# A change to a kernel

A Trainium2 kernel in raw Bass. Each change is traced through the code before it is run; then its result is given, and at the end why.

## The inputs

From the reference program:

~~~python
kernel_name = 'mk_dlrm_tower_d1_rec_r8_2c91ea'
~~~

The reference program's inputs, by name, type and shape:

~~~text
dense_ctx: float32 [1024, 16]
ids: int32 [1024, 32]
tbl_0: float32 [1250, 16]
tbl_1: float32 [125000, 16]
tbl_2: float32 [1000, 16]
tbl_3: float32 [125000, 16]
tbl_4: float32 [1000, 16]
tbl_5: float32 [12500, 16]
tbl_6: float32 [1250, 16]
tbl_7: float32 [1000, 16]
tbl_8: float32 [1000, 16]
tbl_9: float32 [125000, 16]
tbl_10: float32 [1000, 16]
tbl_11: float32 [1000, 16]
tbl_12: float32 [1250, 16]
tbl_13: float32 [125000, 16]
tbl_14: float32 [1000, 16]
tbl_15: float32 [12500, 16]
tbl_16: float32 [125000, 16]
tbl_17: float32 [1000, 16]
tbl_18: float32 [1250, 16]
tbl_19: float32 [125000, 16]
tbl_20: float32 [12500, 16]
tbl_21: float32 [1000, 16]
tbl_22: float32 [1250, 16]
tbl_23: float32 [12500, 16]
tbl_24: float32 [12500, 16]
tbl_25: float32 [125000, 16]
tbl_26: float32 [1000, 16]
tbl_27: float32 [1000, 16]
tbl_28: float32 [1000, 16]
tbl_29: float32 [1250, 16]
tbl_30: float32 [12500, 16]
tbl_31: float32 [12500, 16]
W_top1: float32 [208, 512]
b_top1: float32 [512]
W_top2: float32 [512, 256]
b_top2: float32 [256]
W_top3: float32 [256, 1]
L0_rec_W0: float32 [32, 32, 64]
L0_rec_W1: float32 [32, 64, 64]
L0_rec_W2: float32 [32, 64, 64]
~~~

## The kernel

This version passes the check below. Parts that the changes do not touch are left out, as marked.

~~~python
import concourse.bass as bass
from concourse import mybir
from contextlib import ExitStack
COPIES = "CCCCDABDABDABDABCDABCDABCDABCD"
LIST_PARTS = ((0, 16, 0, 5, 3, 4), (0, 16, 1, 16, 4, 4), (0, 16, 0, 18, 4, 3), (0, 8, 1, 0, 1, 4), (8, 8, 1, 4, 3, 4))
LAYER0_TILES = (1, 2, 3)
EARLY_TILES = (0, 1, 2, 3, 4)
MATES, FIELDS_LISTED = 104, 32
def across_of(q):
    return field_of(MATES + q % FIELDS_LISTED + 4 * (q // FIELDS_LISTED + 1))
def field_of(copy):
    return 8 * "ABCD".index(COPIES[copy // 8]) + copy % 8
def cin_tower_kernel(nc, dense_t, ids, table, first_row, w_top1, b_top1, w_top2, b_top2, w_top3,
                     w0_in, w0_swapped_in, w0_early_in, w1_in, w2_in, y_out):
    fp32, i32 = mybir.dt.float32, mybir.dt.int32
    ALU, ACT = mybir.AluOpType, mybir.ActivationFunctionType
    P = 128
    _, PERIODS, GATHERS = ids.shape
    FIELDS = len(first_row)
    EMB = table.shape[1]
    HID = w1_in.shape[2]
    CTX, BATCH = dense_t.shape
    TOP1, TOP2 = w_top1.shape[1], w_top2.shape[1]
    BT = BATCH // PERIODS
    HALF = 512
    PART = HALF // 2
    N = 2 * HALF
    DH = EMB // 2
    QUAD = P // FIELDS
    PAIR = 2
    EMBS = 2
    TILES = FIELDS // QUAD
    STEPS = 2 * TILES
    UNITS = 2
    QUADS = TILES // UNITS
    SUBS = 2 * PERIODS
    L0 = len(LAYER0_TILES) + 1
    EARLY = len(EARLY_TILES)
    EARLY_PERIODS = 2
    RING0 = 4
    BLOCKS = P // FIELDS
    SPLITS = 2
    SPLIT = BT // SPLITS
    FIRST_GATHERS = GATHERS // SPLITS
    PIECE = QUAD * SPLIT
    EIGHTS = [(first + e, 2 * half + j // 8 + e, step, times) for j, count, half, first, step, times in LIST_PARTS
              for e in range(count // 8)]
    GROUPS = [(0, 4), (4, 4)]
    FIRST = [(0, 2), (2, 3), (5, 3)]
    BUFFERS = 3
    LISTS = 3
    RING = 5
    YV, FIELD = 96, 96
    LENGTH = 8 * len(COPIES)
    LAST = PERIODS - 1
    FIRST_SLOT = 2
    FIRST_UNITS = ([(1, 0, half, u) for half in range(2) for u in range(UNITS)] +
                   [(2, 0, 0, u) for u in range(UNITS)] +
                   [(1, 1, half, u) for half in range(2) for u in range(UNITS)] +
                   [(2, 0, 1, u) for u in range(UNITS)] +
                   [(2, 1, half, u) for half in range(2) for u in range(UNITS)])
    def streams(j):
        if j == FIRST_SLOT:
            return [(1, j), (1, j + 1)]
        if j == SUBS - 1:
            return [(2, j - 1), (2, j)]
        return [(1, j + 1), (2, j - 1)]
    def slot_of(layer, s):
        return max(s - 1, FIRST_SLOT) if layer == 1 else min(s + 1, SUBS - 1)
    def vector_units(j):
        a, b = streams(j)
        if FIRST_SLOT < j < SUBS - 1:
            a, b = b, a
        if j == FIRST_SLOT + 1:
            return [(*stream, half, u) for half in range(2) for stream in (a, b) for u in range(UNITS)]
        if j == SUBS - 1:
            return [(*stream, half, u) for stream in (a, b) for half in range(2) for u in range(UNITS)]
        return [(*stream, half, u) for half in range(2) for u in range(UNITS) for stream in (a, b)]
    MADE = FIRST_UNITS + [unit for j in range(FIRST_SLOT, SUBS) for unit in vector_units(j)]
    def made(layer, s, half, u):
        return MADE.index((layer, s, half, u)) + 1
    def pairs_of(j, half, u):
        return len(FIRST_UNITS) + 2 * UNITS * (j - FIRST_SLOT) + UNITS * half + u + 1
    def taken(layer, s, half, u):
        if s < FIRST_SLOT:
            return made(layer, s, half, u)
        j = slot_of(layer, s)
        if j < SUBS - 1:
            return pairs_of(j, half, u)
        return pairs_of(j, 0, 0) + made(layer, s, half, u) - made(*vector_units(j)[0])
    SQUARES = L0
    ALONE0 = [t for t in EARLY_TILES if t not in LAYER0_TILES]
    FIELDS_AT = {(FIRST_SLOT, 2): 3}
    SUM0 = {(FIRST_SLOT, 3): [(k, 2) for k in (*range(L0 - 1), SQUARES, L0 - 1)]}
    for q in range(4, PERIODS):
        FIELDS_AT[2 * q - 5, 3] = q
    for q in range(3, PERIODS):
        late = q == 3
        SUM0[2 * q - 2, late] = [(k, q) for k in range(3)]
        SUM0[2 * q - 2, 1 + late] = [(SQUARES, q), (L0 - 1, q)]
    STRETCH = GATHERS // 4
    def stretches(q):
        if q == 1:
            return [(0, GATHERS, 0)]
        if q == 2:
            return [(0, 9, 0), (9, 4, taken(2, 0, 0, 0)), (13, 3, taken(2, 0, 0, 1))]
        if q == 3:
            return [(0, 5, taken(1, 1, 1, 0)), (5, 5, taken(2, 0, 1, 0))]
        return [(0, 5, 0), (5, 5, pairs_of(2, 1, 0)), (10, 6, pairs_of(3, 0, 0))]
    Y_FIRST = 13
    TOWER = [(0, 4), (4, 4), (8, 4), (12, 2), (14, 2)]
    TOWER_AT = {(11, 1): (0, 0), (13, 1): (0, 1), (15, 1): (0, 2), (17, 1): (0, 3),
                (19, 1): (1, 0), (21, 1): (1, 1), (23, 1): (1, 2), (25, 1): (1, 3),
                (27, 1): (2, 0), (27, 3): (2, 1), (29, 0): (2, 2), (30, 0): (2, 3),
                (30, 1): (3, 0), (31, 0): (3, 1)}
    def top1_stages(g):
        return 2 if TOWER[g][1] == 4 else 1
    def stages(g):
        return top1_stages(g) + 2
    def stages_before(g):
        return sum(stages(a) for a in range(g))
    def on_vector(q):
        return q < 2
    def products(q):
        return SPLITS * EARLY if q == 0 else EARLY if on_vector(q) else L0
    def made_before(q, k, vector):
        return sum(on_vector(a) == vector for a in range(q + 1) for b in range(products(a)) if (a, b) < (q, k))
    def place0(q, k):
        return (q * EARLY + k if on_vector(q) else k) % RING0
    def order0(q):
        return [*range(EARLY)] if on_vector(q) else [*range(L0 - 1), SQUARES, L0 - 1]
    STEPS0 = EARLY
    assert STEPS0 == L0 + 1
    def steps_before(q):
        return (q + SPLITS - 1) * STEPS0 if q else 0
    def summed_before(q, k):
        return steps_before(q) + order0(q).index(k)
    def turned_by(q):
        return q + SPLITS
    def slot(q, t):
        return q % BUFFERS * TILES + t
    def wait_for(eng, sem, value):
        if value > 0:
            eng.wait_ge(sem, value)
    with ExitStack() as ctx:
        def sb(name, shape, dt=fp32):
            return ctx.enter_context(nc.sbuf_tensor(name, shape, dt))
        def ps(name, shape):
            return ctx.enter_context(nc.psum_tensor(name, shape, fp32))
        def sem(name):
            return ctx.enter_context(nc.semaphore(name))
        w0 = sb("w0", [P, L0 + 2, HID])
        w1 = sb("w1", [P, STEPS, HID])
        w2 = sb("w2", [P, STEPS, HID])
        t1a = sb("t1a", [P, TOP1])
        t1b_yv = sb("t1b_yv", [P, TOP1])
        t1b, yv = t1b_yv[0:HID + CTX, :], t1b_yv[YV:YV + 1, :]
        t2 = sb("t2", [P, TOP1 // P, TOP2])
        t3 = sb("t3", [P, TOP2 // P])
        b1 = sb("b1", [P, TOP1 // P])
        b2 = sb("b2", [P, TOP2 // P])
        ident = sb("ident", [P, P])
        idx = sb("idx", [P, PERIODS, GATHERS], i32)
        emb = [sb(f"emb{n}", [P, GATHERS * EMB]) for n in range(EMBS)]
        rows = sb("rows", [P, BUFFERS * TILES, N])
        mates = sb("mates", [P, N])
        across = sb("across", [P, N])
        squares = sb("squares", [P, HALF])
        prod0 = sb("prod0", [P, RING0, N])
        prod = sb("prod", [P, RING, QUADS, HALF])
        base, base_first = (prod0[:, 0, n * GATHERS:(n + 1) * GATHERS].bitcast(i32) for n in range(2))
        rows_first = rows[:, 0:TILES, :].rearrange("p t n -> p (t n)").rearrange("p (h t n) -> p h t n", h=SPLITS, n=HALF)
        zin12 = [sb(f"zin12{n}", [P, N]) for n in range(2)]
        zin3 = sb("zin3", [P, N])
        za = sb("za", [P, BATCH])
        zb_field = sb("zb_field", [P, N])
        zb, field = zb_field[0:HID + CTX, :], zb_field[FIELD:FIELD + FIELDS, :]
        zc = [sb(f"zc{n}", [P, BT]) for n in range(2)]
        h1 = sb("h1", [P, TOP1 // P, 4 * BT])
        w3_row, b2_row = mates[:, 0:TOP2], mates[0:1, TOP2:2 * TOP2]
        ones, y_last = mates[0:1, HALF:HALF + P], mates[:, HALF + P:HALF + P + 1]
        last_sums = zin12[0][0:HID, :]
        early_w = h1[:, :, :].rearrange("p m b -> p (m b)").rearrange("p (t k) -> p t k", k=HID)
        w0_swapped, w0_early = early_w[:, 0:L0, :], early_w[:, L0:L0 + 2, :]
        w0_early_swapped = early_w[:, L0 + 2:L0 + 4, :]
        x1 = [ps(f"x1{n}", [P, HALF]) for n in "ab"]
        x2 = [ps(f"x2{n}", [P, HALF]) for n in "ab"]
        acc = [ps(f"acc{n}", [P, HALF]) for n in "ab"]
        acc0 = ps("acc0", [P, HALF])
        spread = ps("spread", [P, HALF])
        tower = spread
        top2_last, y_row = acc[1], x1[1][0:1, 0:P]
        field_dram = nc.dram_tensor("field_dram", [LISTS, LENGTH, N], fp32, kind="Internal").ap()
# ... lines 194 to 201 left out
        s_first = [[sem(f"s_first{h}{t}") for t in range(len(FIRST))] for h in range(SPLITS)]
        s_prod0v, s_prod0p = sem("s_prod0v"), sem("s_prod0p")
        s_prod, s_used = sem("s_prod"), sem("s_used")
        s_l0 = sem("s_l0")
# ... lines 206 to 216 left out
        def tower_cols(g):
            first, count = TOWER[g]
            return slice(first * BT, (first + count) * BT)
        def h2_of(g):
            at = TOWER[-1][1] * BT if g == len(TOWER) - 2 else 0
            return h1[:, 0:TOP2 // P, at:at + TOWER[g][1] * BT]
        def y_of(g):
            at = tower_cols(g).start % TOP1
            return yv[:, at:at + TOWER[g][1] * BT]
        def third(p):
            upper = p % 2 if p < LAST - 1 else LAST - p
            return slice(upper * HID, (upper + 1) * HID)
        def sums_alone(layer, s):
            if s < FIRST_SLOT:
                return acc[1] if (layer, s) == (2, 0) else acc[0]
            return acc0 if s % 2 else acc[1]
        def last_group(g):
            return g == len(TOWER) - 1
        def top1_sums(g, j):
            width = TOWER[g][1] * BT
            return (x1[0], acc[0], *x2)[j][:, 0:width] if last_group(g) else tower[:, j * width:(j + 1) * width]
        def x_of(layer, s):
            if s < FIRST_SLOT:
                return (x1, x2)[s]
            return x2 if (layer, s) == (1, 3) else x1 if layer == 1 or s == SUBS - 1 else x2
        def list_eights(queue, h, odd):
            for first, of, step, times in EIGHTS[odd::2]:
                to = bass.AP(field_dram.tensor, (h * LENGTH + first * 8) * HALF,
                             [[PIECE, FIELDS], [step * 8 * HALF, times], [1, PIECE]])
                part = bass.AP(zb_field[:, :].tensor, FIELD * N + h * HALF + of * PIECE,
                               [[N, FIELDS], [0, times], [1, PIECE]])
                queue.dma_start(to, part).then_inc(s_listed_first[h], 16)
        block = ctx.enter_context(nc.Block())
        @block.sync
        def _(sp):
            def list_fields(q):
                sp.wait_ge(s_field, turned_by(q))
                if q >= LISTS:
                    sp.wait_ge(s_prod, made(1, 2 * (q - LISTS) if q > LISTS else 1, 0, UNITS - 1))
                for j, count, half, first, step, times in LIST_PARTS:
                    to = bass.AP(field_dram.tensor, (q % LISTS * LENGTH + first * 8) * N,
                                 [[HALF, 2 * count], [step * 8 * N, times], [1, HALF]])
                    part = bass.AP(zb_field[:, :].tensor, (FIELD + 2 * j) * N + half * HALF,
                                   [[N, 2 * count], [0, times], [1, HALF]])
                    sp.dma_start(to, part).then_inc(s_listed, 16)
                sp.wait_ge(s_listed, q * len(LIST_PARTS) * 16)
            def list_first(h):
                sp.wait_ge(s_field, h + 1)
                list_eights(sp, h, 0)
                sp.wait_ge(s_listed_first[h], len(EIGHTS) * 16)
            def mates_first(h):
                part = bass.AP(field_dram.tensor, (h * LENGTH + MATES) * HALF, [[HALF, P], [1, HALF]])
                sp.dma_start(mates[:, h * HALF:(h + 1) * HALF], part).then_inc(s_mates, 16)
            def rows_of_half(h, g):
                t, count = FIRST[g]
                part = bass.AP(field_dram.tensor, (h * LENGTH + t) * HALF, [[HALF, P], [1, count * HALF]])
                sp.dma_start(rows_first[:, h, t:t + count, :], part).then_inc(s_first[h][g], 16)
            def mates_in(q):
                wait_for(sp, s_prod0v, made_before(q, 0, True))
                wait_for(sp, s_prod0p, made_before(q, 0, False))
                part = bass.AP(field_dram.tensor, (q % LISTS * LENGTH + MATES) * N, [[N, P], [1, N]])
                sp.dma_start(mates[:, :], part).then_inc(s_mates, 16)
                if q < EARLY_PERIODS:
                    return
                for b in range(BLOCKS):
                    at = q % LISTS * LENGTH + MATES + 4 * (b + 1)
                    part = bass.AP(field_dram.tensor, at * N, [[N, FIELDS], [1, N]])
                    sp.dma_start(across[b * FIELDS:(b + 1) * FIELDS, :], part).then_inc(s_across, 16)
            def fields_in(q):
                sp.wait_ge(s_l0, steps_before(q))
                for c in range(2):
                    at = (q % LISTS * LENGTH + MATES) * N + c * HALF
                    part = bass.AP(field_dram.tensor, at, [[N, FIELDS], [1, HALF]])
                    sp.dma_start(squares[c * FIELDS:(c + 1) * FIELDS, :], part).then_inc(s_fields_in, 16)
            def spread_rows(q, t, count, done):
                part = bass.AP(field_dram.tensor, (q % LISTS * LENGTH + t) * N, [[N, P], [1, count * N]])
                to = slot(q, t)
                sp.dma_start(rows[:, to:to + count, :], part).then_inc(done, 16)
            def rows_in(q, g):
                t, count = GROUPS[g]
                if q >= BUFFERS:
                    sp.wait_ge(s_prod, made(2, 2 * (q - BUFFERS) + 1, 1, g))
                wait_for(sp, s_rows[g], (q - 1) * 16)
                spread_rows(q, t, count, s_rows[g])
            def y_send(g):
                if last_group(g):
                    sp.wait_ge(s_last_y, 1)
                else:
                    sp.wait_ge(s_act, stages_before(g + 1))
                sp.dma_start(y_out[tower_cols(g), :].rearrange("b o -> o b"), y_of(g)).then_inc(s_y, 16)
            sp.dma_start(idx[:, :, :], ids).then_inc(s_idx, 16)
            sp.dma_start(w0[:, :, :], w0_in).then_inc(s_w0, 16)
            sp.dma_start(w0_swapped, w0_swapped_in).then_inc(s_w0, 16)
            sp.dma_start(early_w[:, L0:L0 + 4, :], w0_early_in).then_inc(s_w0, 16)
            for w, w_in in ((w1, w1_in), (w2, w2_in)):
                sp.dma_start(w[:, :, :], w_in).then_inc(s_w12, 16)
            sp.dma_start(t1a[:, :], w_top1[0:P, :]).then_inc(s_top, 16)
            sp.dma_start(t1b[:, :], w_top1[P:, :]).then_inc(s_top, 16)
            sp.dma_start(t2[:, :, :], w_top2.rearrange("(t p) n -> p t n", p=P)).then_inc(s_top, 16)
            sp.dma_start(t3[:, :], w_top3.rearrange("(t p) o -> p (t o)", p=P),
                         allow_slow_non_contiguous=True).then_inc(s_top, 16)
            sp.dma_start(b1[:, :], b_top1.rearrange("(t p) -> p t", p=P),
                         allow_slow_non_contiguous=True).then_inc(s_top, 16)
            sp.dma_start(b2[:, :], b_top2.rearrange("(t p) -> p t", p=P),
                         allow_slow_non_contiguous=True).then_inc(s_top, 16)
            sp.dma_start(zb[HID:HID + CTX, :], dense_t).then_inc(s_ctx, 16)
            for h in range(SPLITS):
                list_first(h)
                mates_first(h)
                for g in range(len(FIRST)):
                    rows_of_half(h, g)
            for q in range(1, PERIODS):
                list_fields(q)
                mates_in(q)
                if q >= EARLY_PERIODS:
                    fields_in(q)
                for g in range(len(GROUPS)):
                    rows_in(q, g)
                if q == Y_FIRST:
                    y_send(0)
                    sp.wait_ge(s_y, 16)
            sp.wait_ge(s_prod0p, (PERIODS - 2) * L0)
            sp.dma_start(w3_row, bass.AP(w_top3.tensor, w_top3.offset, [[0, P], [1, TOP2]])).then_inc(s_wide, 16)
            sp.dma_start(b2_row, b_top2.rearrange("(o n) -> o n", o=1)).then_inc(s_wide, 16)
            y_send(1)
            sp.wait_ge(s_y, 32)
            for g in range(2, len(TOWER)):
                y_send(g)
            sp.wait_ge(s_y, len(TOWER) * 16)
        @block.gpsimd
        def _(pool):
            nc.gpsimd.memset(ident[:, :], 0.0).then_inc(s_ident0, 1)
            pool.wait_ge(s_ident0, 1)
            nc.gpsimd.affine_select(out=ident[:, :], in_=ident[:, :], compare_op=ALU.not_equal, fill=1.0,
                                    base=0, pattern=[[-1, P]], channel_multiplier=1).then_inc(s_ident, 1)
            def gather(q, first, count):
                if q >= PERIODS:
                    return
                if first == 0:
                    wait_for(pool, s_turned, turned_by(q - EMBS) if q >= EMBS else 0)
                for j in range(first, first + count):
                    pool.indirect_dma_start(
                        out=emb[q % EMBS][:, j * EMB:(j + 1) * EMB], out_offset=None, in_=table,
                        in_offset=bass.IndirectOffsetOnAxis(ap=idx[:, q, j:j + 1], axis=0)
                    ).then_inc(s_gather_first if (q, j // FIRST_GATHERS) == (0, 0) else s_gather[q % EMBS], 16)
            def gather_early(q):
                for first, count, pairs in stretches(q):
                    wait_for(pool, s_used, pairs)
                    gather(q, first, count)
            def product0(q, k):
                if k == 0:
                    pool.wait_ge(s_mates, (q + SPLITS) * 16)
                    pool.wait_ge(s_across, (q + 1 - EARLY_PERIODS) * BLOCKS * 16)
                if k == 1:
                    pool.wait_ge(s_rows[0], q * 16)
                pool.wait_ge(s_l0, steps_before(q) if q == EARLY_PERIODS else summed_before(q - 1, k) + 1)
                other = across[:, :] if k == 0 else rows[:, slot(q, LAYER0_TILES[k - 1]), :]
                nc.gpsimd.tensor_tensor(prod0[:, k, :], other, mates[:, :], ALU.mult).then_inc(s_prod0p, 1)
            def add_halves(to, z, n, done):
                by_d = z.rearrange("k (b d) -> k b d", d=EMB)
                nc.gpsimd.tensor_tensor(by_d[:, :, 0:DH], by_d[:, :, 0:DH], by_d[:, :, DH:EMB], ALU.add).then_inc(s_eight, 1)
                pool.wait_ge(s_eight, n)
                nc.gpsimd.tensor_tensor(by_d[:, :, 0:QUAD], by_d[:, :, 0:QUAD], by_d[:, :, QUAD:DH], ALU.add).then_inc(s_four, 1)
                pool.wait_ge(s_four, n)
                nc.gpsimd.tensor_tensor(by_d[:, :, 0:PAIR], by_d[:, :, 0:PAIR], by_d[:, :, PAIR:QUAD], ALU.add).then_inc(s_pair, 1)
                pool.wait_ge(s_pair, n)
                nc.gpsimd.tensor_tensor(to, by_d[:, :, 0], by_d[:, :, 1], ALU.add).then_inc(done, 1)
            def halve12(p):
                pool.wait_ge(s_z1, p + 1)
                pool.wait_ge(s_z2, 2 * p + 2)
                add_halves(za[:, p * BT:(p + 1) * BT], zin12[p % 2][:, :], p + p // 2 + 1, s_za)
            def halve3(p):
                pool.wait_ge(s_z3, 2 * p + 2)
                if p == LAST - 1:
                    pool.wait_ge(s_za, PERIODS)
                    wait_for(pool, s_zb, p - 2)
                    add_halves(zc[p // 2 % 2][third(p), :], zin3[third(p), :], PERIODS + p // 2 + 1, s_zc)
                else:
                    wait_for(pool, s_zb, p - 3)
                    add_halves(zc[p // 2 % 2][:, :], zin3[:, :], p + p // 2 + 2, s_zc)
            pool.wait_ge(s_at, 1)
            gather(0, 0, FIRST_GATHERS)
            gather(0, FIRST_GATHERS, FIRST_GATHERS)
            pool.wait_ge(s_turned, SPLITS)
            pool.wait_ge(s_at, 2)
            gather_early(1)
            pool.wait_ge(s_l0, STEPS0)
            gather_early(2)
            gather_early(3)
            gather(3, 10, 2)
            gather(3, 3 * STRETCH, STRETCH)
            halve12(0)
            for k in range(L0):
                product0(2, k)
            gather_early(4)
            for q in range(3, PERIODS):
                for k in range(3):
                    product0(q, k)
                gather(q + 2, 0, STRETCH)
                for k in range(3, L0):
                    product0(q, k)
                gather(q + 2, STRETCH, STRETCH)
                halve12(q - 2)
                gather(q + 2, 2 * STRETCH, STRETCH)
                if q % 2 == 1:
                    halve3(q - 2)
                gather(q + 2, 3 * STRETCH, STRETCH)
            halve12(LAST - 1)
            pool.wait_ge(s_prod0p, (PERIODS - 2) * L0)
            nc.gpsimd.memset(ones, 1.0).then_inc(s_ones, 1)
            halve12(LAST)
            halve3(LAST - 1)
            pool.wait_ge(s_z3, SUBS - 1)
            pool.wait_ge(s_za, PERIODS - 1)
            first = zin3[third(LAST), :].rearrange("k (b d) -> k d b", d=EMB)
            nc.gpsimd.tensor_tensor(last_sums[:, 0:PART].rearrange("k (d b) -> k d b", b=BT), first[:, 0:QUAD, :],
                                    first[:, QUAD:DH, :], ALU.add).then_inc(s_last_four, 1)
        @block.vector
        def _(dve):
            for f, row in enumerate(first_row):
                part = slice(f // FIRST_GATHERS * SPLIT, (f // FIRST_GATHERS + 1) * SPLIT)
                of_field = base_first.rearrange("q (h g) -> q h g", h=SPLITS)[part, :, f % FIRST_GATHERS:f % FIRST_GATHERS + 1]
                last = nc.vector.memset(of_field, row)
            last.then_inc(s_base, 1)
            dve.wait_ge(s_base, 1)
            dve.wait_ge(s_idx, 16)
            nc.vector.tensor_tensor(idx[:, 0, :], idx[:, 0, :], base_first, ALU.add).then_inc(s_at, 1)
            for f, row in enumerate(first_row):
                part = slice(f // GATHERS * BT, (f // GATHERS + 1) * BT)
                last = nc.vector.memset(base[part, f % GATHERS:f % GATHERS + 1], row)
            last.then_inc(s_base, 1)
            dve.wait_ge(s_base, 2)
            base_row = base.rearrange("q (o j) -> q o j", o=1).to_broadcast([P, PERIODS - 1, GATHERS])
            nc.vector.tensor_tensor(idx[:, 1:, :], idx[:, 1:, :], base_row, ALU.add).then_inc(s_at, 1)
            dve.wait_ge(s_w0, 48)
            nc.vector.tensor_tensor(w0[:, 0:L0, :], w0[:, 0:L0, :], w0_swapped, ALU.add).then_inc(s_w0sum, 1)
            nc.vector.tensor_tensor(w0_early, w0_early, w0_early_swapped, ALU.add).then_inc(s_w0sum, 1)
            nc.vector.memset(squares[2 * FIELDS:P, :], 0.0).then_inc(s_w0sum, 1)
            def rows_wait(q, t):
                for g, (start, _) in enumerate(GROUPS):
                    if t == start:
                        dve.wait_ge(s_rows[g], q * 16)
            def first_wait(h, t):
                for g, (start, _) in enumerate(FIRST):
                    if t == start:
                        dve.wait_ge(s_first[h][g], 16)
            def product_first(h, k):
                t = EARLY_TILES[k]
                if (h, k) == (0, 0):
                    dve.wait_ge(s_at, 2)
                if k == 0:
                    dve.wait_ge(s_mates, (h + 1) * 16)
                first_wait(h, t)
                if k >= RING0:
                    dve.wait_ge(s_l0, h * STEPS0 + k - RING0 + 1)
                cols = slice(h * HALF, (h + 1) * HALF)
                nc.vector.tensor_tensor(prod0[:, k % RING0, cols], rows_first[:, h, t, :], mates[:, cols],
                                        ALU.mult).then_inc(s_prod0v, 1)
            def product0(q, k):
                t = EARLY_TILES[k]
                if k == 0:
                    dve.wait_ge(s_mates, (q + SPLITS) * 16)
                rows_wait(q, t)
                dve.wait_ge(s_l0, steps_before(q) + max(k - RING0 + 1, 0))
                nc.vector.tensor_tensor(prod0[:, place0(q, k), :], rows[:, slot(q, t), :], mates[:, :],
                                        ALU.mult).then_inc(s_prod0v, 1)
            def outer(layer, s, half, u):
                n = made(layer, s, half, u) - 1
                q, c = s // 2, s % 2
                if (layer, half) == (1, 0):
                    for t in range(QUADS * u, QUADS * (u + 1)):
                        if q == 0:
                            first_wait(c, t)
                        elif c == 0:
                            rows_wait(q, t)
                if u == 0:
                    dve.wait_ge((s_x1 if layer == 1 else s_x2)[half], s + 1)
                if n >= RING:
                    dve.wait_ge(s_used, taken(*MADE[n - RING]))
                at = slot(q, QUADS * u)
                parts = 2 if n == len(MADE) - 1 else 1
                count = QUADS // parts
                xs = x_of(layer, s)[half][:, :].rearrange("q (o n) -> q o n", o=1).to_broadcast([P, count, HALF])
                for t in range(0, QUADS, count):
                    if q == 0:
                        of_rows = rows_first[:, c, QUADS * u + t:QUADS * u + t + count, :]
                    else:
                        of_rows = rows[:, at + t:at + t + count, c * HALF:(c + 1) * HALF]
                    nc.vector.tensor_tensor(prod[:, n % RING, t:t + count, :], of_rows, xs, ALU.mult).then_inc(s_prod, 1)
            def last_sum3(p):
                s = 2 * p + 1
                dve.wait_ge(s_used, taken(2, s, 1, UNITS - 1))
                dve.wait_ge(s_last_four, 1)
                for c in range(2):
                    wait_for(dve, s_last_add, c)
                    nc.vector.scalar_tensor_tensor(last_sums[:, 0:PART], sums_alone(2, s)[c * HID:(c + 1) * HID, 0:PART], 0.0,
                                                   last_sums[:, 0:PART], ALU.max, ALU.add).then_inc(s_last_add, 1)
                dve.wait_ge(s_last_add, 2)
                nc.vector.tensor_tensor(last_sums[:, 0:2 * BT], last_sums[:, 0:2 * BT], last_sums[:, 2 * BT:PART],
                                        ALU.add).then_inc(s_last_add, 1)
                dve.wait_ge(s_last_add, 3)
                nc.vector.tensor_tensor(zb[0:HID, p * BT:(p + 1) * BT], last_sums[:, 0:BT], last_sums[:, BT:2 * BT],
                                        ALU.add).then_inc(s_zb, 1)
            for k in range(EARLY):
                product_first(0, k)
            for i, unit in enumerate(FIRST_UNITS):
                outer(*unit)
                if i == 2 * UNITS - 1:
                    for k in range(EARLY):
                        product_first(1, k)
            for k in range(EARLY):
                product0(1, k)
            for j in range(FIRST_SLOT, SUBS):
                for unit in vector_units(j):
                    outer(*unit)
            last_sum3(LAST)
            dve.wait_ge(s_wide, 32)
            dve.wait_ge(s_last2, 1)
            nc.vector.scalar_tensor_tensor(w3_row, top2_last[:, 0:TOP2], 0.0, w3_row, ALU.max, ALU.mult,
                                           accum_out=y_last).then_inc(s_last3, 1)
        @block.tensor
        def _(pe):
            def turn_fields(q, towers):
                pe.wait_ge(s_field, turned_by(q - 1))
                wait_for(pe, s_act, towers)
                pe.wait_ge(s_gather[q % EMBS], ((q // EMBS + 1) * GATHERS - (q % EMBS == 0) * FIRST_GATHERS) * 16)
                by_d = emb[q % EMBS][:, :].rearrange("b (n d) -> b d n", d=DH)
                for d in range(DH):
                    part = slice(d % QUAD * FIELDS, (d % QUAD + 1) * FIELDS)
                    mm = nc.tensor.matmul(spread[part, d // QUAD * P:(d // QUAD + 1) * P], by_d[:, d, :], ident[:, :],
                                          start=True, stop=True)
                mm.then_inc(s_turned, 1)
            def turn_first(h):
                wait_for(pe, s_field, h)
                pe.wait_ge(s_gather[0] if h else s_gather_first, FIRST_GATHERS * 16)
                half = emb[0][:, h * FIRST_GATHERS * EMB:(h + 1) * FIRST_GATHERS * EMB]
                by_d = half.rearrange("b (n d) -> b d n", d=QUAD)
                for d in range(QUAD):
                    mm = nc.tensor.matmul(spread[d * FIELDS:(d + 1) * FIELDS, h * P:(h + 1) * P], by_d[:, d, :], ident[:, :],
                                          start=True, stop=True)
                mm.then_inc(s_turned, 1)
            def contract(to, w, operand, first, last):
                for c in range(2):
                    mm = nc.tensor.matmul(to[c * HID:(c + 1) * HID, :], w, operand[:, c * HALF:(c + 1) * HALF],
                                          start=first, stop=last)
                return mm
            def keep_busy(to, times):
                for _ in range(times):
                    nc.tensor.matmul(to, w1[:, 0:2, :].rearrange("p s k -> p (s k)"),
                                     w2[:, 0:TILES, :].rearrange("p s k -> p (s k)"), start=True, stop=True)
            def early_weights(k):
                if EARLY_TILES[k] in LAYER0_TILES:
                    return w0[:, 1 + LAYER0_TILES.index(EARLY_TILES[k]), :]
                return w0_early[:, ALONE0.index(EARLY_TILES[k]), :]
            def layer0_first(k, h):
                pe.wait_ge(s_prod0v, h * EARLY + k + 1)
                if (h, k) == (1, 0):
                    pe.wait_ge(s_x1[1], 1)
                    pe.wait_ge(s_z1a, 1)
                for c in range(2):
                    mm = nc.tensor.matmul(acc0[c * HID:(c + 1) * HID, h * PART:(h + 1) * PART], early_weights(k),
                                          prod0[:, k % RING0, h * HALF + c * PART:h * HALF + (c + 1) * PART],
                                          start=(k == 0), stop=(k == EARLY - 1))
                mm.then_inc(s_l0, 1)
            def layer0(k, q):
                if k == SQUARES and not on_vector(q):
                    pe.wait_ge(s_squares, q + 1 - EARLY_PERIODS)
                    for c in range(2):
                        mm = nc.tensor.matmul(acc0[c * HID:(c + 1) * HID, :], w0[:, SQUARES + c, :], squares[:, :],
                                              start=False, stop=False)
                    mm.then_inc(s_l0, 1)
                    return
                if on_vector(q):
                    pe.wait_ge(s_prod0v, made_before(q, k, True) + 1)
                else:
                    pe.wait_ge(s_prod0p, made_before(q, k, False) + 1)
                if k == 0:
                    wait_for(pe, s_x1[1], 2 * q)
                    wait_for(pe, s_z1, q)
                w = early_weights(k) if on_vector(q) else w0[:, k, :]
                last = EARLY if on_vector(q) else L0
                contract(acc0, w, prod0[:, place0(q, k), :], k == 0, k == last - 1).then_inc(s_l0, 1)
            def outer(j, half, u):
                units = [(*stream, half, u) for stream in streams(j)]
                pe.wait_ge(s_prod, max(made(*unit) for unit in units))
                if (half, u) == (0, 0):
                    if j == FIRST_SLOT:
                        pe.wait_ge(s_z3, SPLITS)
                    elif j > FIRST_SLOT + 1:
                        pe.wait_ge(s_x2[1], j)
                    if j == FIRST_SLOT + 2:
                        pe.wait_ge(s_z2, j)
                for i in range(QUADS):
                    step = half * TILES + QUADS * u + i
                    for side, (layer, s, _, _) in enumerate(units):
                        mm = nc.tensor.matmul(acc[j % 2][side * HID:(side + 1) * HID, :],
                                              (w1 if layer == 1 else w2)[:, step, :],
                                              prod[:, (made(layer, s, half, u) - 1) % RING, i, :],
                                              start=(step == 0), stop=(step == STEPS - 1))
                mm.then_inc(s_used, 1)
            def outer_alone(layer, s, half, u):
                n = made(layer, s, half, u) - 1
                pe.wait_ge(s_prod, n + 1)
                if (half, u) == (0, 0):
# ... lines 621 to 627 left out
                    else:
                        pe.wait_ge(s_z1, PERIODS)
                for i in range(QUADS):
                    step = half * TILES + QUADS * u + i
# ... lines 632 to 691 left out
            pe.wait_ge(s_w0sum, 3)
            for k in range(EARLY):
                layer0_first(k, 0)
                if k == 1:
                    turn_first(1)
            for i, unit in enumerate(FIRST_UNITS):
                outer_alone(*unit)
                if i == 2 * UNITS - 1:
                    for k in range(EARLY):
                        layer0_first(k, 1)
                if i == 3 * UNITS - 1:
# ... lines 703 to 711 left out
            towers, turned = 0, turned_by(2)
            for j in range(FIRST_SLOT, SUBS):
                for i in range(2 * UNITS if j < SUBS - 1 else 4 * UNITS):
                    if j < SUBS - 1:
# ... lines 716 to 722 left out
                    if (j, i) in FIELDS_AT:
                        turn_fields(FIELDS_AT[j, i], towers)
                        turned += 1
                    for k, q in SUM0.get((j, i), []):
                        layer0(k, q)
            last_tower(len(TOWER) - 1, turned)
        @block.scalar
        def _(act):
            def fields_out(q):
                act.wait_ge(s_turned, turned_by(q))
                if q == 1:
                    for h in range(SPLITS):
                        act.wait_ge(s_listed_first[h], len(EIGHTS) * 16)
                else:
                    act.wait_ge(s_listed, (q - 1) * len(LIST_PARTS) * 16)
                by_d = field[:, :].rearrange("n (f g d b) -> n d g f b", f=2, g=DH // QUAD, b=BT)
                turned = spread[:, 0:2 * P].rearrange("q (g f b) -> q g f b", f=2, b=BT)
                for d in range(QUAD):
                    last = nc.scalar.activation(by_d[:, d, :, :, :], turned[d * FIELDS:(d + 1) * FIELDS, :, :, :], ACT.Copy)
                last.then_inc(s_field, 1)
            def fields_first(h):
                act.wait_ge(s_turned, h + 1)
                by_d = field[:, h * HALF:(h + 1) * HALF].rearrange("n (f d b) -> n d f b", f=BLOCKS, b=SPLIT)
                turned = spread[:, h * P:(h + 1) * P].rearrange("q (f b) -> q f b", b=SPLIT)
                for d in range(QUAD):
                    last = nc.scalar.activation(by_d[:, d, :, :], turned[d * FIELDS:(d + 1) * FIELDS, :, :], ACT.Copy)
                last.then_inc(s_field, 1)
                act.wait_ge(s_field, h + 1)
                list_eights(act, h, 1)
            def split_twice(to, of, done):
                for h in range(2):
                    for c in range(2):
                        last = nc.scalar.activation(to[h * HID:(h + 1) * HID, c * PART:(c + 1) * PART],
                                                    of[c * HID:(c + 1) * HID, :], ACT.Relu)
                last.then_inc(done, 1)
            def split_changed_over(to, of, done):
                for block in range(P // FIELDS):
                    at = (block + 1) % 2 * FIELDS
                    for c in range(2):
                        last = nc.scalar.activation(to[block * FIELDS:(block + 1) * FIELDS, c * PART:(c + 1) * PART],
                                                    of[c * HID + at:c * HID + at + FIELDS, :], ACT.Relu)
                last.then_inc(done, 1)
            def split_by_d(to, of, h, done):
                by_d = to.rearrange("k (b d) -> k d b", d=EMB)
                for c in range(2):
                    last = nc.scalar.activation(by_d[:, c * DH:(c + 1) * DH, h * SPLIT:(h + 1) * SPLIT],
                                                of[c * HID:(c + 1) * HID, :].rearrange("k (d b) -> k d b", b=SPLIT), ACT.Relu)
                last.then_inc(done, 1)
            def layer0_half(h):
                return acc0[:, h * PART:(h + 1) * PART]
            def first_sums(layer, h):
                return sums_alone(layer, h)[:, 0:PART]
            def first_input(layer, h, half):
                if layer == 1:
                    act.wait_ge(s_l0, (h + 1) * STEPS0)
                    of, done = layer0_half(h), s_x1[half]
                else:
                    act.wait_ge(s_used, taken(1, h, 1, UNITS - 1))
                    act.wait_ge(s_prod, made(1, h, half, UNITS - 1))
                    of, done = first_sums(1, h), s_x2[half]
                (split_changed_over if half else split_twice)(x_of(layer, h)[half], of, done)
            def first_z(layer, h):
                if layer == 0:
                    act.wait_ge(s_l0, (h + 1) * STEPS0)
                    split_by_d(zin12[0][0:HID, :], layer0_half(h), h, s_z1 if h else s_z1a)
                else:
                    act.wait_ge(s_used, taken(layer, h, 1, UNITS - 1))
                    to, done = (zin12[0][HID:P, :], s_z2) if layer == 1 else (zin3[third(0), :], s_z3)
                    split_by_d(to, first_sums(layer, h), h, done)
            def relu_twice(to, src, done):
                for h in range(2):
                    last = nc.scalar.activation(to[h * HID:(h + 1) * HID, :], src, ACT.Relu)
                last.then_inc(done, 1)
            def relu_changed_over(to, src, done):
                for block in range(P // FIELDS):
                    of = (block + 1) % 2 * FIELDS
                    last = nc.scalar.activation(to[block * FIELDS:(block + 1) * FIELDS, :], src[of:of + FIELDS, :],
                                                ACT.Relu)
                last.then_inc(done, 1)
            def relu_by_d(to, src, c, count):
                by_d = to.rearrange("k (b d) -> k d b", d=EMB)
                return nc.scalar.activation(by_d[:, c * count:(c + 1) * count, :], src.rearrange("k (d b) -> k d b", b=BT),
                                            ACT.Relu)
            def layer0_of(s):
                return acc0[s % 2 * HID:(s % 2 + 1) * HID, :]
            def stream_of(layer, s):
                j = slot_of(layer, s)
                side = streams(j).index((layer, s))
                return acc[j % 2][side * HID:(side + 1) * HID, :]
            def input1(s, half):
                last = (2, s - 2) if s < 4 else (1, 2) if s == 4 else (1, s - 1)
                act.wait_ge(s_prod, made(*last, half, UNITS - 1))
                if half == 0:
                    act.wait_ge(s_l0, steps_before(s // 2 + 1))
                    relu_twice(x_of(1, s)[0], layer0_of(s), s_x1[0])
                else:
                    relu_changed_over(x_of(1, s)[1], layer0_of(s), s_x1[1])
            def input2(s, half):
                act.wait_ge(s_used, taken(1, s, 1, UNITS - 1))
                last = (1, 3) if s == 2 else (1, s) if s == SUBS - 1 else (2, s - 1)
                act.wait_ge(s_prod, made(*last, half, UNITS - 1))
                if half == 0:
                    relu_twice(x_of(2, s)[0], stream_of(1, s), s_x2[0])
                else:
                    relu_changed_over(x_of(2, s)[1], stream_of(1, s), s_x2[1])
            def z1(q):
                if q >= 2:
                    act.wait_ge(s_za, q - 1)
                for c in range(2):
                    last = relu_by_d(zin12[q % 2][0:HID, :], layer0_of(2 * q + c), c, DH)
                last.then_inc(s_z1, 1)
            def z2(s):
                act.wait_ge(s_used, taken(1, s, 1, UNITS - 1))
                relu_by_d(zin12[s // 2 % 2][HID:P, :], stream_of(1, s), s % 2, DH).then_inc(s_z2, 1)
            def z3(s):
                act.wait_ge(s_used, taken(2, s, 1, UNITS - 1))
                wait_for(act, s_zc, s // 4)
                if slot_of(2, s) < SUBS - 1:
                    last = relu_by_d(zin3[third(s // 2), :], stream_of(2, s), s % 2, DH)
                else:
                    for c in range(2):
                        last = relu_by_d(zin3[third(s // 2), :], sums_alone(2, s)[c * HID:(c + 1) * HID, 0:PART], s % 2 * 2 + c, DH // 2)
                last.then_inc(s_z3, 1)
            def zb_out(periods):
                act.wait_ge(s_zc, periods[-1] // 2 + 1)
                for p in periods:
                    nc.scalar.activation(zb[0:HID, p * BT:(p + 1) * BT], zc[p // 2 % 2][third(p), :],
                                         ACT.Copy).then_inc(s_zb, 1)
            def tower_step(g, stage):
                width = TOWER[g][1] * BT
                parts = TOP1 // P // top1_stages(g)
                act.wait_ge(s_tower, stages_before(g) + stage + 1)
                if stage == stages(g) - 1 and g >= 2:
                    act.wait_ge(s_y, 16 if g == 2 else 32)
                if stage < top1_stages(g):
                    for j in range(parts):
                        m = parts * stage + j
                        done = nc.scalar.activation(h1[:, m, 0:width], top1_sums(g, j), ACT.Relu,
                                                    bias=b1[:, m:m + 1])
                elif stage == top1_stages(g):
                    for j in range(TOP2 // P):
                        done = nc.scalar.activation(h2_of(g)[:, j, :], tower[:, j * width:(j + 1) * width], ACT.Relu,
                                                    bias=b2[:, j:j + 1])
                else:
                    done = nc.scalar.activation(y_of(g), tower[0:1, 0:width], ACT.Copy)
                done.then_inc(s_act, 1)
            def square_fields(q):
                act.wait_ge(s_fields_in, (q + 1 - EARLY_PERIODS) * 2 * 16)
                nc.scalar.activation(squares[0:2 * FIELDS, :], squares[0:2 * FIELDS, :], ACT.Square).then_inc(s_squares, 1)
            fields_first(0)
            fields_first(1)
            first_input(1, 0, 0)
            first_input(1, 0, 1)
            first_z(0, 0)
            first_input(2, 0, 0)
            first_input(2, 0, 1)
            first_input(1, 1, 0)
            first_z(1, 0)
            first_input(1, 1, 1)
            fields_out(1)
            first_z(0, 1)
            act.wait_ge(s_top, 6 * 16)
            first_input(2, 1, 0)
            first_input(2, 1, 1)
            first_z(1, 1)
            first_z(2, 0)
            fields_out(2)
            first_z(2, 1)
            input1(2, 0)
            input1(3, 0)
            input1(2, 1)
            input1(3, 1)
            z1(1)
            fields_out(3)
            input2(2, 0)
            square_fields(2)
            input1(4, 0)
            for j in range(FIRST_SLOT + 1, SUBS):
                if j > FIRST_SLOT:
                    input2(j - 1, 1)
                    if j < SUBS - 1:
                        input1(j + 1, 1)
                    if j == SUBS - 1:
                        input2(j, 0)
                        input2(j, 1)
                    if j == FIRST_SLOT + 1:
                        z2(j - 1)
                    z2(j)
                    if j > FIRST_SLOT + 1:
                        z3(j - 2)
                    if j % 4 == 2 and j > 2:
                        zb_out([j // 2 - 3, j // 2 - 2])
                    if (j - 1, 3) in FIELDS_AT:
                        fields_out(FIELDS_AT[j - 1, 3])
                    if j % 2 == 1 and j < SUBS - 1:
                        z1(j // 2 + 1)
                if j < SUBS - 1:
                    input2(j, 0)
                if (j - 1, 3) in TOWER_AT:
                    tower_step(*TOWER_AT[j - 1, 3])
                if j < SUBS - 2:
                    if j % 2 == 0:
                        square_fields(j // 2 + 1)
                    input1(j + 2, 0)
                for i in range(3):
                    if (j, i) in TOWER_AT:
                        tower_step(*TOWER_AT[j, i])
            z3(SUBS - 2)
            zb_out([LAST - 1])
            for j in range(TOP1 // P):
                act.wait_ge(s_last1, j + 1)
                nc.scalar.activation(h1[:, j, 0:TOWER[-1][1] * BT], top1_sums(len(TOWER) - 1, j), ACT.Relu,
                                     bias=b1[:, j:j + 1]).then_inc(s_last_h1, 1)
            tower_step(len(TOWER) - 2, 2)
            act.wait_ge(s_last_row, 1)
            nc.scalar.activation(y_of(len(TOWER) - 1), y_row, ACT.Copy).then_inc(s_last_y, 1)
def kernel(**inputs):
    import numpy as np
    import concourse.bacc as bacc
    from concourse.bass_utils import run_bass_kernel_spmd
    nc = bacc.Bacc("TRN2", target_bir_lowering=False, num_devices=1)
    given = dict(inputs)
    given["dense_t"] = np.asarray(given.pop("dense_ctx")).T
    fields = np.asarray(given["ids"]).shape[1]
    tables = [np.asarray(given.pop(f"tbl_{f}")) for f in range(fields)]
    given["table"] = np.concatenate(tables)
    first_row = [sum(len(t) for t in tables[:f]) for f in range(fields)]
    ids = np.asarray(given["ids"])
    given["ids"] = ids.reshape(16, 64, 2, 16).transpose(2, 1, 0, 3).reshape(128, 16, 16).copy()
    given["ids"][:, 0, :] = ids[0:64].reshape(2, 32, 4, 8).transpose(2, 1, 0, 3).reshape(128, 16)
    p, s = np.arange(128)[:, None], np.arange(16)[None, :]
    m = np.array([[field_of(a + t) for t in range(8)] for a in range(128)])
    h = p % 32 + 32 * ((p // 32 + s // 8) % 2)
    for name in ("L0_rec_W1", "L0_rec_W2"):
        given[name] = np.asarray(given[name])[np.tile(m, 2), h]
    w0 = np.asarray(given.pop("L0_rec_W0"))
    def pairs(operands):
        direct, swapped = np.zeros((2, 128, len(operands), w0.shape[2]), w0.dtype)
        seen = set()
        for k, other in enumerate(operands):
            for q in range(128):
                a, b = field_of(q + MATES), other(q)
                if (a, b) not in seen:
                    direct[q, k] = w0[a, b]
                    if a != b:
                        swapped[q, k] = w0[b, a]
                    seen |= {(a, b), (b, a)}
        return direct, swapped, seen
    def tile(t):
        return lambda q: m[q, t]
# ... lines 973 to 986 left out
    for name, value in given.items():
        a = np.ascontiguousarray(value)
        arrays[f"in_{name}"] = a
        aps[name] = nc.dram_tensor(f"in_{name}", a.shape, mybir.dt.from_np(a.dtype), kind="ExternalInput").ap()
    batch = inputs["ids"].shape[0]
    y = nc.dram_tensor("out_y", (batch, 1), mybir.dt.float32, kind="ExternalOutput").ap()
# ... lines 993 to 997 left out
~~~

## The check

Each version is built for the chip and then run in the instruction-level simulator with its race detector on. The run must end, and the outputs must be finite and agree with the reference within bounds. A version can fail by a data race, a semaphore race, a deadlock, NaN or inf, wrong values, a read of memory that it has not written, or a refusal by the build. The simulator fills memory that was never written with NaN and refuses most reads of bytes that still belong to an earlier tile.

## Change 1, to the kernel above

~~~diff
--- before.py
+++ after.py
@@ -36,7 +36,7 @@
     SUBS = 2 * PERIODS
     L0 = len(LAYER0_TILES) + 1
     EARLY = len(EARLY_TILES)
-    EARLY_PERIODS = 2
+    EARLY_PERIODS = 3
     RING0 = 4
     BLOCKS = P // FIELDS
     SPLITS = 2
@@ -91,7 +91,7 @@
     SQUARES = L0
     ALONE0 = [t for t in EARLY_TILES if t not in LAYER0_TILES]
     FIELDS_AT = {(FIRST_SLOT, 2): 3}
-    SUM0 = {(FIRST_SLOT, 3): [(k, 2) for k in (*range(L0 - 1), SQUARES, L0 - 1)]}
+    SUM0 = {(FIRST_SLOT, 3): [(k, 2) for k in range(EARLY)]}
     for q in range(4, PERIODS):
         FIELDS_AT[2 * q - 5, 3] = q
     for q in range(3, PERIODS):
@@ -120,7 +120,7 @@
     def stages_before(g):
         return sum(stages(a) for a in range(g))
     def on_vector(q):
-        return q < 2
+        return q < EARLY_PERIODS
     def products(q):
         return SPLITS * EARLY if q == 0 else EARLY if on_vector(q) else L0
     def made_before(q, k, vector):
@@ -406,8 +406,6 @@
             gather(3, 10, 2)
             gather(3, 3 * STRETCH, STRETCH)
             halve12(0)
-            for k in range(L0):
-                product0(2, k)
             gather_early(4)
             for q in range(3, PERIODS):
                 for k in range(3):
@@ -529,6 +527,9 @@
             for j in range(FIRST_SLOT, SUBS):
                 for unit in vector_units(j):
                     outer(*unit)
+                if j == FIRST_SLOT:
+                    for k in range(EARLY):
+                        product0(2, k)
             last_sum3(LAST)
             dve.wait_ge(s_wide, 32)
             dve.wait_ge(s_last2, 1)
@@ -895,7 +896,6 @@
             z1(1)
             fields_out(3)
             input2(2, 0)
-            square_fields(2)
             input1(4, 0)
             for j in range(FIRST_SLOT + 1, SUBS):
                 if j > FIRST_SLOT:
~~~

### Trace

1. Hunks in order.
 - `EARLY_PERIODS` 2→3: touches across loads, `fields_in`, `square_fields`, and the waits on `s_across`, `s_squares`, `s_fields_in`.
 - `SUM0[(2, 3)]` now lists k = 0..4 for period 2 (`acc0`, `s_l0`).
 - `on_vector` follows `EARLY_PERIODS`: changes `made_before`, `place0`, `order0`, `products`.
 - gpsimd loses its four `product0(2, k)` (`prod0`, `s_prod0p`).
 - vector gains five `product0(2, k)` after slot 2 (`prod0`, `s_prod0v`).
 - scalar loses `square_fields(2)` (`squares`, `s_squares`).

2. `prod0` places for period 2. `place0(2,k)` = (10+k)%4 = 2,3,0,1,2. Vector waits `s_l0 >= steps_before(2) + max(k-3,0)`, where `steps_before(2)` = 3·5 = 15, so k=0..3 wait for all of periods 0 and 1. k=4 reuses place 2 and waits for 16, the completion of `layer0(0,2)`, which read place 2. That reuse is ordered. PE waits `made_before(2,k,True)+1` = 15+k+1, matching 10+5 earlier increments of `s_prod0v`.

3. Inputs of the new products: are mates and rows present? `s_mates >= 64` counts two first halves plus periods 1 and 2. `rows_wait(2,0)` and `rows_wait(2,4)` ask for 32 on each group, the value after `rows_in(2, g)`. `mates_in(3)` waits `s_prod0v >= 20` (10+5+5), so the overwrite follows the five new reads. Slots 16..23 are next written by `rows_in(5, g)`, behind `s_prod` of (2,5), long after on the same vector queue. Both operands are SBUF tiles of the same shape [128,1024] as in period 1.

4. Weights: `early_weights` for tiles 0 and 4 reads `w0_early`, which lives in `h1`. Could a tower stage have overwritten it? The first entry of `TOWER_AT` is (11,1), while period 2 is contracted at (2,3). `input1(4,0)` waits for `s_l0` 20 and precedes the tower stages on the scalar queue. The bytes are intact.

5. Hand-over to gpsimd at period 3. `product0(3,0)` waits `s_mates >= 80`, `s_across >= (3+1-3)*4*16` = 64, and, since q equals `EARLY_PERIODS`, `s_l0 >= steps_before(3)` = 20. `mates_in(3)` is now the first to load `across`, with four increments of 16. `fields_in(3)` gives `s_fields_in` 32; `square_fields(3)` at j=4 waits for 32; PE waits `s_squares >= 1`. These counts agree. For q=4, `summed_before(3,k)+1` = 21 for k=0, again consistent. The unused squares of period 2 leave no stale wait here.

6. Does the moved product block slot 2 or 3? Vector first issues all eight units of slot 2, then waits for mates, rows and `s_l0` 15. PE reaches `layer0(0,2)` after its fourth pair of slot 2, wanting `s_x1[1] >= 4` and `s_z1 >= 2`, which `input1(3,1)` and `z1(1)` supply without period 2's products. `input1(4,0)` needs 20 of `s_l0`, and vector needs its output only in slot 3. No cycle appears in the printed lines. Parts of PE's prologue and slot loop are left out, `outer_alone` partly and the body of `last_tower` wholly; they are not judged.

7. The other readers of `s_prod0p`. Its only printed increment is in gpsimd's `product0`. Before, q=2..15 gave 14·4 = 56. Now `for q in range(3, PERIODS)` runs q=3..15, three calls plus one each: first trip reaches 4, q=9 reaches 28, q=15 reaches 52. In-loop waits follow: `mates_in(15)` asks for `made_before(15,0,False)` = 12·4 = 48, reachable. PE's last wait is 52, also reachable.

8. Two waits use a literal: sync after its loop, `sp.wait_ge(s_prod0p, (PERIODS - 2) * L0)`, and gpsimd after `halve12(LAST - 1)`, the same expression. Both still ask for 14·4 = 56. The total is 52, and no product follows in gpsimd's program. Gpsimd therefore never issues `memset(ones, 1.0)`, `halve12(LAST)` or the last halves; sync never loads `w3_row` or sends `y_send(1)`.

9. Consequence on others: vector's `last_sum3` waits `s_last_four >= 1`, produced only after gpsimd's stuck wait. Scalar's last stage of g=3 waits `s_y >= 32`, which needs `y_send(1)`. All remain blocked. `s_prod0p` could not be raised by the new vector products, which increment `s_prod0v`.

10. Weighing: the new buffer accesses are ordered, and their counts agree through period 15. The literal 56 against a ceiling of 52 is certain on every schedule and no earlier fault was found. The forecast is that the run will stall near the end, with sync and gpsimd waiting for ever.

Verdict before the run: it deadlocks (chance of passing: 2 in 100).

### Result

The version deadlocked.

~~~text
DeadlockException: Deadlock detected!
simulate(): machine quiescent with 15 timeline(s) still parked — deadlock:
  Core 0: SP is stuck at I-424 (DMACopy, kernel.py:339): s_prod0p (Sem128) is 52 and must be >= 56. Everything found on this core that adds to it has run; PL I-1546 (TensorTensor, kernel.py:374) is the last in program order.
  Core 0: PL is stuck at I-1575 (Memset, kernel.py:424): 
~~~

## Trying a fix

Step 8 found this fault. The message has SP stuck at `s_prod0p` 52 against 56, step 8's total and literal. PL is stuck at a Memset, its own condition cut, which fits `memset(ones, 1.0)`. Both waits must count gpsimd's periods from `EARLY_PERIODS`.

~~~diff
--- before.py
+++ after.py
@@ -336,5 +336,5 @@
                     y_send(0)
                     sp.wait_ge(s_y, 16)
-            sp.wait_ge(s_prod0p, (PERIODS - 2) * L0)
+            sp.wait_ge(s_prod0p, (PERIODS - EARLY_PERIODS) * L0)
             sp.dma_start(w3_row, bass.AP(w_top3.tensor, w_top3.offset, [[0, P], [1, TOP2]])).then_inc(s_wide, 16)
             sp.dma_start(b2_row, b_top2.rearrange("(o n) -> o n", o=1)).then_inc(s_wide, 16)
@@ -421,5 +421,5 @@
                 gather(q + 2, 3 * STRETCH, STRETCH)
             halve12(LAST - 1)
-            pool.wait_ge(s_prod0p, (PERIODS - 2) * L0)
+            pool.wait_ge(s_prod0p, (PERIODS - EARLY_PERIODS) * L0)
             nc.gpsimd.memset(ones, 1.0).then_inc(s_ones, 1)
             halve12(LAST)
~~~

Both waits now ask for (16 - 3) * 4 = 52, the exact total, so they still hold the writes into `mates` until gpsimd's last product has finished. The tail's other printed waits count events that the change leaves alone. The risk is a fault the stall hid, such as a wrong value from period 2's weights or a dependence on a left-out line. The printed weights and orders agree, so a pass is likely. Chance of passing: 90 in 100.

The patched version passed the check.

The run confirms that 52 closes the stall and that the tail behind both waits completes without a race or wrong values; the patched version was not run on a chip. The patch cures the fault: each wait again stands for gpsimd's last product. It adds no order beyond that and gives up no part of the change. No run tested either hunk alone. The printed lines show no other place to mend.

## Why change 1 failed

The rule that decides the case comes from the code: a wait must not ask for more than all the increments that its semaphore can receive. Before the change, periods 2 to 15 all ran on gpsimd, so the literal 2 in both waits happened to equal the first of gpsimd's periods.

A chip would hang too (not run), since no instruction supplies the missing four. The Trainium skill's page "Debugging Trainium Hangs" lists unsatisfiable semaphore waits as a usual cause.

The trace in hindsight. Steps 7 and 8 decided it, and they hold.

Step 9 is false in where scalar stops: "Scalar's last stage of g=3 waits `s_y >= 32` ... All remain blocked". Scalar does not reach that stage. Before it stands `zb_out([LAST - 1])`, which waits for `s_zc` 14 // 2 + 1 = 8. The loop's `halve3` calls, p = 1, 3, ..., 13, give 7, and the eighth, `halve3(LAST - 1)`, stands behind gpsimd's stuck wait.

Step 6 left the hidden PE lines open. The patched version's pass settles that the moved products cause no cycle under the checker, and that the hand-over in steps 2 to 5 holds there.

To carry over. When work moves between engines with separate counting semaphores, recount each semaphore's total and check every wait on it, including those after the loops whose literals encode the old split.
